# A change to a kernel

A Trainium2 kernel in raw Bass. Each change is traced through the code before it is run; then its result is given, and at the end why.

## The inputs

From the reference program:

~~~python
kernel_name = 'mk_gnn_resnorm_d1_gnn_r64_4ea468'
_drawn_inputs = setup_inputs
def setup_inputs(seed: int=0):
    np.random.seed(seed)
    _w = jnp.asarray
    def _rec_inputs():
        import jax
        import jax.numpy as jnp
        _gk = jax.random.key(seed)
        x = -8.776e-05 + 1 * jax.random.normal(jax.random.fold_in(_gk, 1), (100000, 256), jnp.float32)
        src = jax.random.randint(jax.random.fold_in(_gk, 2), (25000,), 0, 100000, jnp.int32)
        dst = jax.random.randint(jax.random.fold_in(_gk, 3), (25000,), 0, 100000, jnp.int32)
        _o = jnp.argsort(dst, stable=True)
        src = src[_o]
        dst = dst[_o]
        return (x, src, dst)
    x, src, dst = _rec_inputs()
    def _L0_gnn_setup():
        import jax, jax.numpy as jnp
        import numpy as np
        N_NODES = 20000
        N_EDGES = 5000
        D = 256
        N_LAYERS = 3
        BN_EPS = 1e-05
        key = jax.random.key(seed)
        ks = jax.random.split(key, 5)
        x = jax.random.normal(ks[0], (N_NODES, D), dtype=jnp.float32)
        src = jax.random.randint(ks[1], (N_EDGES,), 0, N_NODES)
        dst = jax.random.randint(ks[2], (N_EDGES,), 0, N_NODES)
        scale = 1.0 / np.sqrt(D)
        thetas = jax.random.normal(ks[3], (N_LAYERS, D, D), dtype=jnp.float32) * scale
        phis = jax.random.normal(ks[4], (N_LAYERS, D, D), dtype=jnp.float32) * scale
        gammas = jnp.ones((N_LAYERS, D), dtype=jnp.float32)
        betas = jnp.zeros((N_LAYERS, D), dtype=jnp.float32)
        return {'x': x, 'src': src, 'dst': dst, 'thetas': thetas, 'phis': phis, 'gammas': gammas, 'betas': betas}
    _L0_gnn_all = _L0_gnn_setup()
    _L0_gnn_in = {k: v for k, v in _L0_gnn_all.items() if k in ('thetas', 'phis', 'gammas', 'betas')}
    del _L0_gnn_all
    return {'x': x, 'src': src, 'dst': dst, 'L0_gnn_thetas': _L0_gnn_in['thetas'], 'L0_gnn_phis': _L0_gnn_in['phis'], 'L0_gnn_gammas': _L0_gnn_in['gammas'], 'L0_gnn_betas': _L0_gnn_in['betas']}
def setup_inputs(seed=0):
    import zlib
    import numpy as np
    out = dict(_drawn_inputs(seed))
    spreads = {'L0_gnn_gammas': (1.0, 0.2), 'L0_gnn_betas': (0.0, 0.1)}
    factors = {}
    for name, (base, spread) in spreads.items():
        noise = np.random.default_rng([zlib.crc32(name.encode()), seed]).standard_normal(out[name].shape)
        drawn = base * np.exp(spread * noise) if base else spread * noise
        out[name] = jnp.asarray(drawn.astype(out[name].dtype))
    for name, factor in factors.items():
        out[name] = (out[name] * factor).astype(out[name].dtype)
    return out
~~~

## The kernel

This version passes the check below. Parts that the changes do not touch are left out, as marked.

~~~python
import concourse.bass as bass
from concourse import mybir
from contextlib import ExitStack
def loop(engine, count, step, peeled=1):
    head = min(peeled, count - 1)
    for i in range(head):
        step(i, i == 0, False)
    if count - 1 > head:
        with engine.Fori(head, count - 1) as i:
            step(i, False, False)
    step(count - 1, count == 1, True)
class Chain:
    def __init__(self, engine, sem):
        self.engine, self.sem, self.base, self.count, self.per_step = engine, sem, 0, 0, None
    def step(self, i):
        if self.per_step is None and self.count:
            self.per_step = self.count
        self.base = 0 if self.per_step is None else i * self.per_step
        self.count = 0
    def mark(self, instruction):
        self.count += 1
        instruction.then_inc(self.sem, 1)
    def after(self):
        self.engine.wait_ge(self.sem, self.base + self.count)
def gnn_program(nc, x, src, dst, thetas, phis, gammas, betas, out):
    f32, i32 = mybir.dt.float32, mybir.dt.int32
# ... lines 27 to 30 left out
    P = 128
    N, D = x.shape
    E = src.shape[0]
    LAYERS = thetas.shape[0]
    KD = D // P
    EPS = 1e-5
    EP = -(-E // 1024) * 1024
    NT = EP // P
    TC = NT // 2
    G = 4
    GE = G * P
    STEPS = EP // (2 * GE)
    NG = 2 * STEPS
    LOW = 512
    LOW_BITS = 9
    HC = -(-(N + 1) // (2 * LOW))
# ... lines 47 to 53 left out
    BY_DVE = 2
    R = 6
# ... lines 56 to 65 stand in the diff
    sorted_meta = nc.dram_tensor("sorted_meta", (EP, 2), i32).ap()
    sorted_row = nc.dram_tensor("sorted_row", (EP + 2,), f32).ap()
    start_row = nc.dram_tensor("start_row", (EP,), bf16).ap()
# ... lines 69 to 75 stand in the diff
            return ctx.enter_context(nc.sbuf_tensor(name, shape, dt))
        def pb(name, shape, dt, ctx=whole):
            return ctx.enter_context(nc.psum_tensor(name, shape, dt))
        sort_signals, sorting_done = [], ExitStack()
        def signal(name):
            sort_signals.append(sorting_done.enter_context(nc.semaphore(name)))
            return sort_signals[-1]
        ident = sb("ident", [P, P], f32)
        ones = sb("ones", [P, P], f32)
        ones_bf = sb("ones_bf", [3, P], bf16)
        gat_src = sb("gat_src", [P, NT], i32)
        gat_dst = sb("gat_dst", [P, NT], i32)
        ask = sb("ask", [P, 2, G], i32)
# ... lines 89 to 94 stand in the diff
        bet = sb("bet", [P, KD, LAYERS], f32)
        sorting = ExitStack()
        with sorting:
# ... lines 98 to 109 left out
            with ExitStack() as ctx:
# ... lines 111 to 116 left out
                tp = [pb(f"tp{s}", [P, NT], f32, ctx) for s in range(2)]
# ... lines 118 to 127 left out
                with nc.Block() as block:
                    @block.sync
                    def _(sp):
# ... lines 131 to 156 left out
                    def _(pool):
# ... lines 158 to 178 left out
                    def _(dve):
# ... lines 180 to 198 left out
                    def _(pe):
                        pe.wait_ge(s_const, 1)
                        pe.wait_ge(s_rawf, 1)
                        for which in range(2):
                            for c in range(2):
                                last = nc.tensor.transpose(tp[which][:, c * TC:(c + 1) * TC], rawf[:, which, c, :], ident[0:TC, 0:TC])
                        last.then_inc(s_tp, 1)
# ... lines 206 to 211 left out
                base = sb("base", [HC, 2], f32, ctx)
# ... lines 213 to 224 left out
                        def step(i, first, last):
                            for b in range(2):
                                g = 2 * i + b
                                if not first:
                                    dve.wait_ge(hot_used, g - 1)
                                for j in range(G):
                                    t = G * g + j
                                    nc.vector.tensor_scalar(hot_high[:, b, j, :], iota_high[:], high_col[:, bass.ds(t, 1)], None, ALU.is_equal)
                                    ins = nc.vector.tensor_scalar(hot_low[:, b, j, :], iota_low[:], low_col[:, bass.ds(t, 1)], None, ALU.is_equal)
                                ins.then_inc(hot_ready, 1)
# ... lines 235 to 275 left out
                    def _(sp):
                        sp.wait_ge(s_table, 1)
                        sp.dma_start(position_table.rearrange("(c h l) o -> h c (l o)", c=2, l=LOW), table[:]).then_inc(s_stored, 16)
                        sp.wait_ge(s_stored, 16)
            with ExitStack() as ctx:
# ... lines 281 to 290 left out
                before = sb("before", [P, 2, G], f32, ctx)
# ... lines 292 to 302 left out
                with nc.Block() as block:
                    @block.sync
                    def _(sp):
                        def step(i, first, last):
                            for b in range(2):
                                g = 2 * i + b
                                if not first:
                                    sp.wait_ge(rows_ready, g - 1)
                                sp.dma_start(highs[:, b, :], high_row[bass.ds(g * GE, GE)].partition_broadcast(HC)).then_inc(highs_in[b], 16)
                                if not first:
                                    sp.wait_ge(keys_used, g - 1)
                                sp.dma_start(keys[:, b, :], src_row[bass.ds(g * GE, GE)].partition_broadcast(P)).then_inc(keys_in[b], 16)
                        loop(sp, STEPS, step)
# ... lines 316 to 381 left out
                    def _(dve):
# ... lines 383 to 430 left out
                    def _(pool):
                        def step(i, first, last):
                            for b in range(2):
                                g = 2 * i + b
                                pool.wait_ge(pos_ready, g + 1)
                                pool.nop(nofuse=True)
                                for j in range(G):
                                    nc.gpsimd.indirect_dma_start(sorted_meta[:, :], bass.IndirectOffsetOnAxis(ap=pos[:, b, j:j + 1], axis=0),
                                                                 row[:, b, j, :], None).then_inc(scattered[b], 16)
                        loop(pool, STEPS, step)
                        for b in range(2):
                            pool.wait_ge(scattered[b], 64 * STEPS)
                            pool.nop(nofuse=True)
# ... lines 444 to 449 left out
        def look_up(i, start=False):
            for b in range(2):
# ... lines 452 to 459 left out
                for j in range(G):
                    nc.gpsimd.indirect_dma_start(told[:, b, j:j + 1], None, position_table[:, :],
                                                 bass.IndirectOffsetOnAxis(ap=ask[:, b, j:j + 1], axis=0)).then_inc(pos_in[b], 16)
        layering = ExitStack()
        mask = sb("mask", [P, EP], bf16, layering)
        with ExitStack() as ctx:
# ... lines 466 to 468 left out
            nxt = sb("nxt", [TC, 2, P], f32, ctx)
            cols = sb("cols", [TC, 3, 2, P], f32, ctx)
# ... lines 471 to 476 stand in the diff
                                    "dst_cols")]
            m_in, row_out, shift_in, pens_out, mask_in = [whole.enter_context(nc.semaphore(n))
                                                          for n in ("m_in", "row_out", "shift_in", "pens_out", "mask_in")]
            with nc.Block() as block:
                @block.sync
                def _(sp):
# ... lines 483 to 485 left out
                    sp.dma_start(sorted_row[EP + 1:EP + 2].unsqueeze(0), edge[:, 1:2]).then_inc(row_out, 16)
                    sp.wait_ge(here_ready, 1)
                    sp.dma_start(sorted_row[1:EP + 1].rearrange("(c t p) -> t c p", c=2, p=P), here[:]).then_inc(row_out, 16)
# ... lines 489 to 498 left out
                def _(dve):
# ... lines 500 to 508 left out
                    nc.vector.tensor_copy(gat_dst[:], tp[1][:, :]).then_inc(dst_cols, 1)
# ... lines 510 to 514 left out
                    chain.mark(nc.vector.scalar_tensor_tensor(flag[:], here[:], float(N), nxt[:], ALU.is_ge, ALU.max))
                    chain.after()
# ... lines 517 to 524 stand in the diff
                        for c in range(2):
                            ins = nc.tensor.transpose(tp[s][:, c * TC:(c + 1) * TC], cols[:, s, c, :], ident[0:TC, 0:TC])
                        ins.then_inc(signal_, 1)
                    pe.wait_ge(dst_ready, 1)
                    turn(1, dst_turned)
                    pe.wait_ge(cols_ready, 1)
                    turn(0, tp_ready)
                    turn(2, tp_ready)
                @block.gpsimd
                def _(pool):
                    pool.wait_ge(dst_cols, 1)
                    for i in range(IN_MASKS):
                        look_up(i, i == 0)
        with nc.Block() as block:
            @block.gpsimd
            def _(pool):
                for spent in sort_signals:
                    pool.sem_clear(spent)
# ... lines 543 to 545 left out
        for layer in range(LAYERS):
            one = layer == 0
            more = layer < LAYERS - 1
            with ExitStack() as ctx:
                L = str(layer)
# ... lines 551 to 555 left out
                own = sb("own" + L, [P, 2, G, D], f32, ctx)
                idx = sb("idx" + L, [P, 2, 2, G], i32, ctx)
# ... lines 558 to 574 left out
                signals = [whole.enter_context(nc.semaphore(n + L)) for n in names]
                (idx_ready, j_turned, j_high, j_ready, i_high, i_ready, yz_ready, sum_ready,
                 agg_ready, sq_ready, row_turned, row_ready, s_dve) = signals[:13]
# ... lines 578 to 583 stand in the diff
                        def gather(i, first, last):
                            for b in range(2):
                                g = 2 * i + b
                                if layer == 1:
                                    pool.wait_ge(pos_kept, g + 1)
                                if not first:
# ... lines 590 to 595 stand in the diff
                                if one:
                                    ins = nc.gpsimd.tensor_copy(idx[:, b, 1, :], gat_src[:, bass.ds(G * g, G)])
                                ins.then_inc(idx_ready, 1)
                                pool.wait_ge(idx_ready, g + 1)
                                pool.nop(nofuse=True)
                                from_ = x if one else agg_rows[layer - 1]
                                for j in range(G):
                                    nc.gpsimd.indirect_dma_start(fresh[:, b, j, :], None, from_[:, :],
                                                                 bass.IndirectOffsetOnAxis(ap=idx[:, b, 0, j:j + 1], axis=0)).then_inc(j_in[b], 16)
                                if one:
                                    for j in range(G):
                                        nc.gpsimd.indirect_dma_start(own[:, b, j, :], None, x[:, :],
                                                                     bass.IndirectOffsetOnAxis(ap=idx[:, b, 1, j:j + 1], axis=0)).then_inc(i_in[b], 16)
# ... lines 609 to 625 left out
                    def _(sp):
                        sp.dma_start(w_raw[:, 0, :, :], thetas[layer].rearrange("(m o) i -> o m i", o=P)).then_inc(w_in, 16)
                        sp.dma_start(w_raw[:, 1, :, :], phis[layer].rearrange("(m o) i -> o m i", o=P)).then_inc(w_in, 16)
                        def load_pen(g, b):
                            sp.dma_start(pen[:, b, :], end_row[bass.ds(g * GE, GE)].unsqueeze(0)).then_inc(pen_in[b], 16)
                        def load_own(g, b):
# ... lines 632 to 640 stand in the diff
                        def store_cols(g, b):
# ... lines 642 to 644 left out
                        def step(i, first, last):
                            for b in range(2):
                                g = 2 * i + b
                                if not last:
                                    if not one:
                                        sp.wait_ge(i_full, g + 1)
# ... lines 651 to 656 stand in the diff
                                        store_rows(g - 2, b)
# ... lines 658 to 662 left out
                        for b in range(2):
# ... lines 664 to 669 stand in the diff
                        for s in range(2):
# ... lines 671 to 734 left out
                    def _(act):
# ... lines 736 to 778 left out
                    def _(dve):
# ... lines 780 to 835 left out
                        def link(ins):
                            n[0] += 1
                            ins.then_inc(s_dve, 1)
                            dve.wait_ge(s_dve, n[0])
# ... lines 840 to 844 left out
                        nc.vector.tensor_scalar(stat[:, 2, :], stat[:, 2, :], 0.0, EPS, ALU.max, ALU.add).then_inc(var_ready, 1)
# ... lines 846 to 848 left out
                        link(nc.vector.tensor_tensor(stat[:, 5, :], stat[:, 0, :], bn_a[:], ALU.mult))
# ... lines 850 to 867 stand in the diff
                              sb("sd" + kind, [P, 2, rows_], f32, ctx), sb("rstd" + kind, [P, 2, rows_], f32, ctx),
                              sb("shift" + kind, [P, 2, rows_], f32, ctx))
# ... lines 870 to 958 stand in the diff
                    for k in range(KD):
# ... lines 960 to 995 stand in the diff
                    def link(ins):
                        chain.mark(ins)
                        chain.after()
                    for k in range(KD):
                        ins = nc.vector.tensor_scalar(spread[:, k, :], ones[:], bn_b[:, k:k + 1], None, ALU.mult)
                    ins.then_inc(spread_ready, 1)
# ... lines 1002 to 1017 stand in the diff
                                dve.wait_ge(added_f, n + 1)
                            elif kind == "b" and r % 2 == 0:
                                dve.wait_ge(added_b, PAIRS * n + r // 2 + 1)
# ... lines 1021 to 1025 left out
                            ins = nc.vector.bn_aggr(aggr[0:np_, s, r, :], bstats[0:np_, s, r, :])
                        chain.mark(ins)
# ... lines 1028 to 1063 stand in the diff
                                                       bias=shift[0:np_, s, r:r + 1], scale=rstd[0:np_, s, r:r + 1])
                            if kind == "b" and r % 2:
# ... lines 1066 to 1129 stand in the diff
    import concourse.bacc as _bacc
    from concourse import mybir as _mybir
# ... lines 1132 to 1142 left out
~~~

## The check

Each version is built for the chip and then run in the instruction-level simulator with its race detector on. The run must end, and the outputs must be finite and agree with the reference within bounds. A version can fail by a data race, a semaphore race, a deadlock, NaN or inf, wrong values, a read of memory that it has not written, or a refusal by the build. The simulator fills memory that was never written with NaN and refuses most reads of bytes that still belong to an earlier tile.

## Change 1, to the kernel above

~~~diff
--- before.py
+++ after.py
@@ -56,10 +56,10 @@
     BLOCK_ROWS = P * R
     PAIRS = R // 2
     BLOCKS = N // BLOCK_ROWS
-    BLOCK_STEPS = BLOCKS // 4
     REST = N - BLOCKS * BLOCK_ROWS
     RR = max((r for r in range(2, R + 1, 2) if REST % r == 0 and REST // r <= P), default=0)
-    assert (REST == 0 or RR) and STEPS > 6 and BLOCK_STEPS > STEPS
+    assert (REST == 0 or RR) and STEPS > 6
+    assert R == 6 and all(((q * 171) >> 9) == q // 3 for q in range((N >> 8) + 1))
     src_row = nc.dram_tensor("src_row", (EP,), f32).ap()
     high_row = nc.dram_tensor("high_row", (EP,), f32).ap()
     position_table = nc.dram_tensor("position_table", (HIGHS * LOW, 1), i32).ap()
@@ -69,7 +69,7 @@
     end_row = nc.dram_tensor("end_row", (EP,), bf16).ap()
     agg_rows = [nc.dram_tensor(f"agg_rows{l}", (EP + 1, D), f32).ap() for l in range(LAYERS - 1)]
     agg_cols = [nc.dram_tensor(f"agg_cols{l}", (NG, P, KD * GE), f32).ap() for l in range(LAYERS)]
-    done_rows = nc.dram_tensor("done_rows", (EP, D), f32).ap()
+    own_rows = nc.dram_tensor("own_rows", (NG, P, G * D), f32).ap()
     whole = ExitStack()
     with whole:
         def sb(name, shape, dt, ctx=whole):
@@ -89,6 +89,7 @@
         told = sb("told", [P, 2, G], i32)
         gat_pos = sb("gat_pos", [P, NT], i32)
         put_src = sb("put_src", [P, NT], i32)
+        need = sb("need", [P, NG], i32)
         bn_a = sb("bn_a", [P, KD], f32)
         bn_b = sb("bn_b", [P, KD], f32)
         gam = sb("gam", [P, KD, LAYERS], f32)
@@ -471,6 +472,7 @@
             flag = sb("flag", [TC, 2, P], f32, ctx)
             pen = sb("pen", [TC, 2, 2, P], bf16, ctx)
             edge = sb("edge", [1, 2], f32, ctx)
+            third = sb("third", [P, NG], i32, ctx)
             tp = [pb(f"tq{s}", [P, NT], f32, ctx) for s in range(3)]
             (here_ready, edge_ready, pens_ready, cols_ready, tp_ready, s_dve, dst_ready, dst_turned, dst_cols) = [
                 signal(n) for n in ("here_ready", "edge_ready", "pens_ready", "cols_ready", "tp_ready", "s_dve4", "dst_ready", "dst_turned",
@@ -517,8 +519,16 @@
                     nc.vector.tensor_scalar(pen[:, 1, :, :], flag[:], END_PENALTY, None, ALU.mult).then_inc(pens_ready, 1)
                     nc.vector.scalar_tensor_tensor(cols[:, 2, :, :], flag[:], SKIP, here[:], ALU.mult, ALU.add).then_inc(cols_ready, 1)
                     dve.wait_ge(tp_ready, 2)
-                    for s, to in ((0, gat_src), (2, put_src)):
-                        nc.vector.tensor_copy(to[:], tp[s][:, :])
+                    nc.vector.tensor_copy(put_src[:], tp[2][:, :])
+                    chain.mark(nc.vector.tensor_copy(gat_src[:], tp[0][:, :]))
+                    chain.after()
+                    chain.mark(nc.vector.tensor_single_scalar(third[:], gat_src[:].rearrange("p (g j) -> p g j", j=G)[:, :, G - 1], 8, ALU.logical_shift_right))
+                    chain.after()
+                    chain.mark(nc.vector.tensor_scalar(third[:], third[:], 171.0, None, ALU.mult))
+                    chain.after()
+                    chain.mark(nc.vector.tensor_single_scalar(third[:], third[:], 9, ALU.logical_shift_right))
+                    chain.after()
+                    nc.vector.tensor_scalar(need[:], third[:], 1.0, None, ALU.add)
                 @block.tensor
                 def _(pe):
                     def turn(s, signal_):
@@ -578,6 +588,7 @@
                 i_turned, (j_full, i_full) = (signals[13], (None, None)) if one else (None, signals[13:])
                 j_in, i_in, pen_in, agg_out, row_out = [[whole.enter_context(nc.semaphore(f"{n}{b}_{L}")) for b in range(2)]
                                                         for n in ("j_in", "i_in", "pen_in", "agg_out", "row_out")]
+                own_out = [whole.enter_context(nc.semaphore(f"own_out{b}")) for b in range(2)] if one else None
                 with nc.Block() as block:
                     @block.gpsimd
                     def _(pool):
@@ -590,6 +601,7 @@
                                     pool.wait_ge(j_turned, g - 1)
                                     if one:
                                         pool.wait_ge(i_turned, g - 1)
+                                        pool.wait_ge(own_out[b], 16 * i)
                                     pool.nop(nofuse=True)
                                 cols = gat_dst if one else gat_pos
                                 ins = nc.gpsimd.tensor_copy(idx[:, b, 0, :], cols[:, bass.ds(G * g, G)])
@@ -632,9 +644,16 @@
                             if not one:
                                 sp.dma_start(own[:, b, :, :].rearrange("p a d -> p (a d)"),
                                              agg_cols[layer - 1][bass.ds(g, 1), :, :].rearrange("a p f -> p (a f)")).then_inc(i_in[b], 16)
+                        def store_own(g, i, b):
+                            sp.wait_ge(i_in[b], 64 * i + 64)
+                            sp.dma_start(own_rows[bass.ds(g, 1), :, :].rearrange("a p f -> p (a f)"),
+                                         own[:, b, :, :].rearrange("p a d -> p (a d)")).then_inc(own_out[b], 16)
                         for b in range(2):
                             load_own(b, b)
                             load_pen(b, b)
+                        if one:
+                            for b in range(2):
+                                store_own(b, 0, b)
                         def store_rows(g, b):
                             sp.wait_ge(row_ready, g + 1)
                             sp.dma_start(agg_rows[layer][bass.ds(g * GE, GE), :].rearrange("(a p) d -> p a d", p=P), rows[:, b, :, :]).then_inc(row_out[b], 16)
@@ -651,6 +670,8 @@
                                         load_own(g + 2, b)
                                     sp.wait_ge(yz_ready, 2 * g + 2)
                                     load_pen(g + 2, b)
+                                    if one:
+                                        store_own(g + 2, i + 1, b)
                                 if not (first and b == 0):
                                     store_cols(g - 1, 1 - b)
                                     if more and not first:
@@ -664,6 +685,8 @@
                             if more:
                                 sp.wait_ge(row_out[b], 16 * STEPS)
                             sp.wait_ge(agg_out[b], 16 * STEPS)
+                            if one:
+                                sp.wait_ge(own_out[b], 16 * STEPS)
                     @block.tensor
                     def _(pe):
                         pe.wait_ge(w_in, 32 * (layer + 1))
@@ -850,18 +873,23 @@
                         nc.vector.tensor_tensor(bn_b[:], bet[:, :, layer], stat[:, 5, :], ALU.subtract)
         layering.close()
         with ExitStack() as ctx:
+            NX = 7
+            SLOTS = 35
+            PUTS = 8
+            AHEAD = 10
+            last_block = BLOCKS + (1 if REST else 0) - 1
+            shapes = [(P, R)] * BLOCKS + ([(REST // RR, RR)] if REST else [])
+            after_block = [(g + 1) * (last_block + 1) // SLOTS - 1 for g in range(SLOTS)]
+            groups_after = [[g for g in range(SLOTS) if after_block[g] == n] for n in range(last_block + 1)]
+            late_groups = range(SLOTS, NG)
             spread = sb("spread", [P, KD, P], f32, ctx)
-            base_row = sb("base_row", [P, 2, D], f32, ctx)
             base_part = sb("base_part", [P, 3, 2, D], bf16, ctx)
-            base_left = sb("base_left", [P, 2, 2, D], f32, ctx)
             base3 = sb("base3", [P, 2, D], bf16, ctx)
-            xin = sb("xin", [P, 4, R, D], f32, ctx)
-            xout = sb("xout", [P, 4, R, D], f32, ctx)
+            xb = sb("xb", [P, NX, R, D], f32, ctx)
+            slot = sb("slot", [P, SLOTS, G, D], f32, ctx)
             own = sb("own_f", [P, 2, KD, GE], f32, ctx)
-            act_cols = sb("act_cols", [P, 2, KD, GE], f32, ctx)
-            xs = sb("xs", [P, 2, G, D], f32, ctx)
-            yf = sb("yf", [P, 2, G, D], f32, ctx)
-            idx = sb("idx_f", [P, 2, G], i32, ctx)
+            base_row = slot[:, SLOTS - 1, 0:2, :]
+            base_left = [slot[:, SLOTS - 2, 2 * h:2 * h + 2, :] for h in range(2)]
             work = {}
             for kind, rows_ in (("b", R), ("f", G)):
                 work[kind] = (sb("bstats" + kind, [P, 2, rows_, 6], f32, ctx), sb("aggr" + kind, [P, 2, rows_, 2], f32, ctx),
@@ -870,89 +898,89 @@
             sum_ps = [pb(f"sum_ps{s}", [P, R, D], f32, ctx) for s in range(2)]
             fin_ps = pb("fin_ps", [P, G, D], f32, ctx)
             names = ("spread_ready", "spread_turned", "base_ready", "s_dve", "added_b", "added_f", "aggr_b", "aggr_f", "sd_b", "sd_f",
-                     "norm_b", "norm_f", "y_b", "y_f", "act_ready", "idx_ready")
+                     "norm_b", "norm_f", "y_b", "y_f", "act_ready", "stored")
             (spread_ready, spread_turned, base_ready, s_dve, added_b, added_f, aggr_b, aggr_f, sd_b, sd_f,
-             norm_b, norm_f, y_b, y_f, act_ready, idx_ready) = [whole.enter_context(nc.semaphore(n + "_o")) for n in names]
-            x_in, out_done = [[whole.enter_context(nc.semaphore(f"{n}{k}")) for k in range(4)] for n in ("x_in", "out_done")]
-            own_in, xs_in, done_out = [[whole.enter_context(nc.semaphore(f"{n}{b}_o")) for b in range(2)]
-                                       for n in ("own_in", "xs_in", "done_out")]
+             norm_b, norm_f, y_b, y_f, act_ready, stored) = [whole.enter_context(nc.semaphore(n + "_o")) for n in names]
+            x_in, out_done = [[whole.enter_context(nc.semaphore(f"{n}{k}")) for k in range(NX)] for n in ("x_in", "out_done")]
+            own_in = [whole.enter_context(nc.semaphore(f"own_in{b}_o")) for b in range(2)]
+            slot_in = [whole.enter_context(nc.semaphore(f"slot_in{b}_o")) for b in range(AHEAD)]
+            put = [whole.enter_context(nc.semaphore(f"put{b}")) for b in range(PUTS)]
             x_blocks = x[0:BLOCKS * BLOCK_ROWS, :].rearrange("(n p r) d -> n p (r d)", p=P, r=R)
             out_blocks = out[0:BLOCKS * BLOCK_ROWS, :].rearrange("(n p r) d -> n p (r d)", p=P, r=R)
-            tail = [(P, R)] * (BLOCKS - 4 * BLOCK_STEPS) + ([(REST // RR, RR)] if REST else [])
-            def stages(engine, step, tail_step, edges_over=lambda: None):
-                step(0, True, False, True, True)
-                with engine.Fori(1, STEPS - 1) as i:
-                    step(i, False, False, True, True)
-                step(STEPS - 1, False, False, True, False)
-                edges_over()
-                if BLOCK_STEPS - 1 > STEPS:
-                    with engine.Fori(STEPS, BLOCK_STEPS - 1) as i:
-                        step(i, False, False, False, False)
-                step(BLOCK_STEPS - 1, False, True, False, False)
-                for k in range(len(tail)):
-                    tail_step(k)
+            def rows_of(g):
+                if SLOTS <= g < SLOTS + NX:
+                    return xb[:, (last_block + 1 + g - SLOTS) % NX, 0:G, :]
+                return slot[:, g if g < SLOTS else g - SLOTS - NX, :, :]
+            def block_of(rows_, blocks, n):
+                return blocks[n, :, :] if n < BLOCKS else rows_[N - REST:N, :].rearrange("(p r) d -> p (r d)", r=RR)
+            def buffer_of(n):
+                np_, r_ = shapes[n]
+                return xb[0:np_, n % NX, 0:r_, :].rearrange("p r d -> p (r d)")
             with nc.Block() as block:
                 @block.sync
                 def _(sp):
-                    def load(i, k, np_=P, r_=R):
-                        if np_ == P and r_ == R:
-                            from_ = x_blocks[bass.ds(4 * i + k, 1), :, :].rearrange("a p f -> p (a f)")
+                    def load(n):
+                        sp.dma_start(buffer_of(n), block_of(x, x_blocks, n)).then_inc(x_in[n % NX], 16)
+                    def store(n):
+                        sp.wait_ge(y_b, PAIRS * (n + 1))
+                        sp.dma_start(block_of(out, out_blocks, n), buffer_of(n)).then_inc(out_done[n % NX], 16)
+                    def credit(n):
+                        sp.wait_ge(out_done[n % NX], 16 * (n // NX) + 16)
+                        sp.sem_inc(stored, 1)
+                    def load_cols(g):
+                        if g >= 2:
+                            sp.wait_ge(added_f, g - 1)
+                        sp.dma_start(own[:, g % 2, :, :].rearrange("p k f -> p (k f)"), agg_cols[LAYERS - 1][g, :, :]).then_inc(own_in[g % 2], 16)
+                    def load_rows(g):
+                        if g == SLOTS - 2:
+                            sp.wait_ge(base_ready, 1)
+                        if g >= SLOTS + NX:
+                            before = g - SLOTS - NX
+                            sp.wait_ge(put[before % PUTS], 64 * (before // PUTS) + 64)
+                        sp.dma_start(rows_of(g).rearrange("p a d -> p (a d)"), own_rows[g, :, :]).then_inc(slot_in[g % AHEAD], 16)
+                    for n in range(NX - 2):
+                        load(n)
+                        if n < 2:
+                            load_cols(n)
+                            load_rows(n)
+                    for n in range(last_block + 1):
+                        store(n)
+                        if n >= 2:
+                            credit(n - 2)
+                        if n + NX - 2 <= last_block:
+                            load(n + NX - 2)
                         else:
-                            from_ = x[N - REST:N, :].rearrange("(p r) d -> p (r d)", r=RR)
-                        sp.dma_start(xin[0:np_, k, 0:r_, :].rearrange("p r d -> p (r d)"), from_).then_inc(x_in[k], 16)
-                    def load_own(g, b):
-                        sp.dma_start(own[:, b, :, :].rearrange("p k f -> p (k f)"),
-                                     agg_cols[LAYERS - 1][bass.ds(g, 1), :, :].rearrange("a p f -> p (a f)")).then_inc(own_in[b], 16)
-                    def store(i, k, np_=P, r_=R):
-                        sp.wait_ge(y_b, PAIRS * (4 * i + k + 1))
-                        if np_ == P and r_ == R:
-                            to = out_blocks[bass.ds(4 * i + k, 1), :, :].rearrange("a p f -> p (a f)")
-                        else:
-                            to = out[N - REST:N, :].rearrange("(p r) d -> p (r d)", r=RR)
-                        sp.dma_start(to, xout[0:np_, k, 0:r_, :].rearrange("p r d -> p (r d)")).then_inc(out_done[k], 16)
-                    for b in range(2):
-                        load_own(b, b)
-                    for k in range(4):
-                        load(0, k)
-                    def store_group(g, b):
-                        sp.wait_ge(y_f, g + 1)
-                        sp.dma_start(done_rows[bass.ds(g * GE, GE), :].rearrange("(a p) d -> p a d", p=P), yf[:, b, :, :]).then_inc(done_out[b], 16)
-                    def step(i, first, last, edges, ahead):
-                        for k in range(4):
-                            b = k // 2
-                            g = 2 * i + b
-                            if not last or k < len(tail):
-                                sp.wait_ge(added_b, PAIRS * (4 * i + k + 1))
-                                load(i + 1, k, *(tail[k] if last else ()))
-                            if k % 2 and ahead:
-                                sp.wait_ge(act_ready, g + 1)
-                                load_own(g + 2, b)
-                            if k or not first:
-                                store(i if k else i - 1, (k - 1) % 4)
-                            if k % 2 == 0 and edges and (k or not first):
-                                store_group(g - 1, 1 - b)
-                        if last:
-                            store(i, 3)
-                    stages(sp, step, lambda k: store(BLOCK_STEPS, k, *tail[k]), lambda: store_group(NG - 1, 1))
-                    for k in range(4):
-                        sp.wait_ge(out_done[k], 16 * (BLOCK_STEPS + (k < len(tail))))
-                    for b in range(2):
-                        sp.wait_ge(done_out[b], 16 * STEPS)
+                            load_rows(SLOTS + n + NX - 3 - last_block)
+                        for g in groups_after[n]:
+                            if 0 < g and g + 1 < SLOTS:
+                                load_cols(g + 1)
+                                load_rows(g + 1)
+                    load_cols(SLOTS)
+                    for n in (last_block - 1, last_block):
+                        credit(n)
+                        load_rows(SLOTS + n + NX - 1 - last_block)
+                    load_cols(SLOTS + 1)
+                    for g in range(SLOTS + NX, NG):
+                        load_rows(g)
+                        load_cols(g - NX + 2)
+                    for g in range(NG - NX + 2, NG):
+                        load_cols(g)
                 @block.gpsimd
                 def _(pool):
-                    def step(i, first, last):
-                        for b in range(2):
-                            g = 2 * i + b
-                            if not first:
-                                pool.wait_ge(added_f, g - 1)
-                                pool.nop(nofuse=True)
-                            nc.gpsimd.tensor_copy(idx[:, b, :], gat_src[:, bass.ds(G * g, G)]).then_inc(idx_ready, 1)
-                            pool.wait_ge(idx_ready, g + 1)
-                            pool.nop(nofuse=True)
-                            for j in range(G):
-                                nc.gpsimd.indirect_dma_start(xs[:, b, j, :], None, x[:, :],
-                                                             bass.IndirectOffsetOnAxis(ap=idx[:, b, j:j + 1], axis=0)).then_inc(xs_in[b], 16)
-                    loop(pool, STEPS, step)
+                    for g in range(NG):
+                        needed = pool.value_load(need[P - 1:P, g:g + 1], min_val=1, max_val=last_block + 1)
+                        pool.wait_ge(y_f, g + 1)
+                        pool.wait_ge(stored, needed)
+                        if g >= PUTS:
+                            pool.wait_ge(put[g % PUTS], 64 * (g // PUTS))
+                        pool.nop(nofuse=True)
+                        for j in range(G):
+                            t = G * g + j
+                            nc.gpsimd.indirect_dma_start(out[:, :], bass.IndirectOffsetOnAxis(ap=put_src[:, t:t + 1], axis=0),
+                                                         rows_of(g)[:, j, :], None, bounds_check=N - 1, oob_is_err=False).then_inc(put[g % PUTS], 16)
+                    for b in range(PUTS):
+                        pool.wait_ge(put[b], 64 * len(range(b, NG, PUTS)))
+                        pool.nop(nofuse=True)
                 @block.tensor
                 def _(pe):
                     pe.wait_ge(spread_ready, 1)
@@ -960,36 +988,35 @@
                         ins = nc.tensor.matmul(fin_ps[:, 0, k * P:(k + 1) * P], spread[:, k, :], ident[:], start=True, stop=True)
                     ins.then_inc(spread_turned, 1)
                     pe.wait_ge(base_ready, 1)
-                    def add_block(i, k, np_, r_, start):
-                        n = 4 * i + k
-                        pe.wait_ge(x_in[k], 16 * i + 16)
+                    def add_block(n):
+                        np_, r_ = shapes[n]
+                        pe.wait_ge(x_in[n % NX], 16 * (n // NX) + 16)
                         for q in range(0, r_, 2):
-                            if not start:
+                            if n >= 2:
                                 pe.wait_ge(y_b, PAIRS * (n - 2) + q // 2 + 1)
-                            to = sum_ps[k % 2][0:np_, q:q + 2, :].rearrange("p r d -> p (r d)")
-                            nc.tensor.matmul(to, ident[0:np_, 0:np_], xin[0:np_, k, q:q + 2, :].rearrange("p r d -> p (r d)"), start=True, stop=False)
+                            to = sum_ps[n % 2][0:np_, q:q + 2, :].rearrange("p r d -> p (r d)")
+                            nc.tensor.matmul(to, ident[0:np_, 0:np_], xb[0:np_, n % NX, q:q + 2, :].rearrange("p r d -> p (r d)"), start=True, stop=False)
                             ins = nc.tensor.matmul(to, ones_bf[0:3, 0:np_], base3[0:3, :, :].rearrange("p r d -> p (r d)"), start=False, stop=True)
                             ins.then_inc(added_b, 1 if q + 2 < r_ else PAIRS - q // 2)
-                    def add_group(i, b, start):
-                        g = 2 * i + b
-                        pe.wait_ge(xs_in[b], 64 * i + 64)
+                    def add_group(g):
+                        pe.wait_ge(slot_in[g % AHEAD], 16 * (g // AHEAD) + 16)
                         pe.wait_ge(act_ready, g + 1)
-                        if not start:
+                        if g:
                             pe.wait_ge(y_f, g)
                         for q in range(0, G, 2):
                             nc.tensor.matmul(fin_ps[:, q:q + 2, :].rearrange("p r d -> p (r d)"), ident[:],
-                                             xs[:, b, q:q + 2, :].rearrange("p r d -> p (r d)"), start=True, stop=False)
+                                             rows_of(g)[:, q:q + 2, :].rearrange("p r d -> p (r d)"), start=True, stop=False)
                             for j in (q, q + 1):
                                 for k in range(KD):
-                                    ins = nc.tensor.matmul(fin_ps[:, j, k * P:(k + 1) * P], act_cols[:, b, k, j * P:(j + 1) * P], ident[:],
+                                    ins = nc.tensor.matmul(fin_ps[:, j, k * P:(k + 1) * P], own[:, g % 2, k, j * P:(j + 1) * P], ident[:],
                                                            start=False, stop=(j == q + 1 and k == KD - 1))
                         ins.then_inc(added_f, 1)
-                    def step(i, first, last, edges, ahead):
-                        for k in range(4):
-                            add_block(i, k, P, R, first and k < 2)
-                            if k % 2 and edges:
-                                add_group(i, k // 2, first and k == 1)
-                    stages(pe, step, lambda k: add_block(BLOCK_STEPS, k, *tail[k], False))
+                    for n in range(last_block + 1):
+                        add_block(n)
+                        for g in groups_after[n]:
+                            add_group(g)
+                    for g in late_groups:
+                        add_group(g)
                 @block.vector
                 def _(dve):
                     chain = Chain(dve, s_dve)
@@ -1002,16 +1029,15 @@
                     dve.wait_ge(spread_turned, 1)
                     for r in range(2):
                         link(nc.vector.tensor_scalar(base_row[:, r, :], fin_ps[:, 0, :], 0.0, None, ALU.max))
-                    link(nc.vector.tensor_copy(base_part[:, 0, :, :], base_row[:]))
-                    link(nc.vector.tensor_tensor(base_left[:, 0, :, :], base_row[:], base_part[:, 0, :, :], ALU.subtract))
-                    link(nc.vector.tensor_copy(base_part[:, 1, :, :], base_left[:, 0, :, :]))
-                    link(nc.vector.tensor_tensor(base_left[:, 1, :, :], base_left[:, 0, :, :], base_part[:, 1, :, :], ALU.subtract))
-                    link(nc.vector.tensor_copy(base_part[:, 2, :, :], base_left[:, 1, :, :]))
+                    link(nc.vector.tensor_copy(base_part[:, 0, :, :], base_row))
+                    link(nc.vector.tensor_tensor(base_left[0], base_row, base_part[:, 0, :, :], ALU.subtract))
+                    link(nc.vector.tensor_copy(base_part[:, 1, :, :], base_left[0]))
+                    link(nc.vector.tensor_tensor(base_left[1], base_left[0], base_part[:, 1, :, :], ALU.subtract))
+                    link(nc.vector.tensor_copy(base_part[:, 2, :, :], base_left[1]))
                     link(nc.vector.tensor_scalar(base3[:], base_part[:, 0, :, :], ident[:, 0:1], None, ALU.mult))
                     link(nc.vector.scalar_tensor_tensor(base3[:], base_part[:, 1, :, :], ident[:, 1:2], base3[:], ALU.mult, ALU.add))
                     nc.vector.scalar_tensor_tensor(base3[:], base_part[:, 2, :, :], ident[:, 2:3], base3[:], ALU.mult, ALU.add).then_inc(base_ready, 1)
-                    set_up = chain.count
-                    def factors(kind, n, s, ps, aggr_, sd_, y_, norm_, np_, r_, base):
+                    def factors(kind, n, s, ps, aggr_, sd_, y_, norm_, np_, r_):
                         bstats, aggr, sd, rstd, shift = work[kind]
                         for r in range(r_):
                             if kind == "f" and r == 0:
@@ -1028,36 +1054,28 @@
                         chain.after()
                         nc.vector.tensor_scalar(sd[0:np_, s, 0:r_], aggr[0:np_, s, 0:r_, 1], EPS, None, ALU.add).then_inc(aggr_, 1)
                         dve.wait_ge(sd_, n + 1)
-                        if base:
+                        if n >= 2:
                             dve.wait_ge(y_, PAIRS * (n - 1) if kind == "b" else n - 1)
                         chain.mark(nc.vector.reciprocal(rstd[0:np_, s, 0:r_], sd[0:np_, s, 0:r_]))
                         chain.after()
                         nc.vector.scalar_tensor_tensor(shift[0:np_, s, 0:r_], aggr[0:np_, s, 0:r_, 0], -1.0, rstd[0:np_, s, 0:r_],
                                                        ALU.mult, ALU.mult).then_inc(norm_, 1)
-                    def of_block(i, k, np_, r_, start):
-                        factors("b", 4 * i + k, k % 2, sum_ps[k % 2], aggr_b, sd_b, y_b, norm_b, np_, r_, not start)
-                    def of_group(i, b, start):
-                        factors("f", 2 * i + b, b, fin_ps, aggr_f, sd_f, y_f, norm_f, P, G, not start)
-                    MARKS = 3
-                    def step(i, first, last, edges, ahead):
-                        chain.base = set_up + MARKS * (6 * i if edges else 6 * STEPS + 4 * (i - STEPS))
-                        chain.count = 0
-                        for k in range(4):
-                            of_block(i, k, P, R, first and k < 2)
-                            if k % 2 and edges:
-                                of_group(i, k // 2, first)
-                    def tail_step(k):
-                        chain.base, chain.count = set_up + MARKS * (6 * STEPS + 4 * (BLOCK_STEPS - STEPS) + k), 0
-                        of_block(BLOCK_STEPS, k, *tail[k], False)
-                    stages(dve, step, tail_step)
+                    def of_block(n):
+                        factors("b", n, n % 2, sum_ps[n % 2], aggr_b, sd_b, y_b, norm_b, *shapes[n])
+                    def of_group(g):
+                        factors("f", g, g % 2, fin_ps, aggr_f, sd_f, y_f, norm_f, P, G)
+                    for n in range(last_block + 1):
+                        of_block(n)
+                        for g in groups_after[n]:
+                            of_group(g)
+                    for g in late_groups:
+                        of_group(g)
                 @block.scalar
                 def _(act):
-                    def normalise(kind, n, s, ps, to, aggr_, sd_, norm_, np_, r_, freed):
+                    def normalise(kind, n, s, ps, to, aggr_, sd_, norm_, np_, r_):
                         _, _, sd, rstd, shift = work[kind]
                         act.wait_ge(aggr_, n + 1)
                         nc.scalar.activation(sd[0:np_, s, 0:r_], sd[0:np_, s, 0:r_], ACT.Sqrt).then_inc(sd_, 1)
-                        if freed:
-                            act.wait_ge(*freed)
                         act.wait_ge(norm_, n + 1)
                         for r in range(r_):
                             ins = nc.scalar.activation(to[0:np_, r, :], ps[0:np_, r, :], ACT.Identity,
@@ -1066,64 +1084,25 @@
                                 ins.then_inc(y_b, 1 if r + 1 < r_ else PAIRS - r // 2)
                         if kind == "f":
                             ins.then_inc(y_f, 1)
-                    def activate(g, i, b):
-                        act.wait_ge(own_in[b], 16 * i + 16)
+                    def activate(g):
+                        act.wait_ge(own_in[g % 2], 16 * (g // 2) + 16)
                         for k in range(KD):
-                            ins = nc.scalar.activation(act_cols[:, b, k, :], own[:, b, k, :], ACT.Relu, bias=bn_b[:, k:k + 1], scale=bn_a[:, k:k + 1])
+                            ins = nc.scalar.activation(own[:, g % 2, k, :], own[:, g % 2, k, :], ACT.Relu, bias=bn_b[:, k:k + 1], scale=bn_a[:, k:k + 1])
                         ins.then_inc(act_ready, 1)
-                    for b in range(2):
-                        activate(b, 0, b)
-                    def of_block(i, k, np_, r_):
-                        n = 4 * i + k
-                        freed = None if isinstance(i, int) and i == 0 else (out_done[k], 16 * i)
-                        normalise("b", n, k % 2, sum_ps[k % 2], xout[:, k, :, :], aggr_b, sd_b, norm_b, np_, r_, freed)
-                    def step(i, first, last, edges, ahead):
-                        for k in range(4):
-                            of_block(i, k, P, R)
-                            if k % 2 and edges:
-                                b = k // 2
-                                g = 2 * i + b
-                                normalise("f", g, b, fin_ps, yf[:, b, :, :], aggr_f, sd_f, norm_f, P, G, None if first else (done_out[b], 16 * i))
-                                if ahead:
-                                    activate(g + 2, i + 1, b)
-                    stages(act, step, lambda k: of_block(BLOCK_STEPS, k, *tail[k]))
-        with ExitStack() as ctx:
-            SLOTS = max(n for n in range(2, 6) if NG % n == 0)
-            yo = sb("yo", [P, SLOTS, G, D], f32, ctx)
-            idx = sb("idx_p", [P, SLOTS, G], i32, ctx)
-            idx_ready = whole.enter_context(nc.semaphore("idx_ready_p"))
-            yo_in, put = [[whole.enter_context(nc.semaphore(f"{n}{b}_p")) for b in range(SLOTS)] for n in ("yo_in", "put")]
-            with nc.Block() as block:
-                @block.sync
-                def _(sp):
-                    def step(i, first, last):
-                        for b in range(SLOTS):
-                            g = SLOTS * i + b
-                            if not first:
-                                sp.wait_ge(put[b], 64 * i)
-                                sp.nop(nofuse=True)
-                                sp.wait_ge(yo_in[b], 16 * i)
-                            sp.dma_start(yo[:, b, :, :], done_rows[bass.ds(g * GE, GE), :].rearrange("(a p) d -> p a d", p=P)).then_inc(yo_in[b], 16)
-                    loop(sp, NG // SLOTS, step)
-                @block.gpsimd
-                def _(pool):
-                    def step(i, first, last):
-                        for b in range(SLOTS):
-                            g = SLOTS * i + b
-                            if not first:
-                                pool.wait_ge(put[b], 64 * i)
-                                pool.nop(nofuse=True)
-                            nc.gpsimd.tensor_copy(idx[:, b, :], put_src[:, bass.ds(G * g, G)]).then_inc(idx_ready, 1)
-                            pool.wait_ge(idx_ready, g + 1)
-                            pool.wait_ge(yo_in[b], 16 * i + 16)
-                            pool.nop(nofuse=True)
-                            for j in range(G):
-                                nc.gpsimd.indirect_dma_start(out[:, :], bass.IndirectOffsetOnAxis(ap=idx[:, b, j:j + 1], axis=0),
-                                                             yo[:, b, j, :], None, bounds_check=N - 1, oob_is_err=False).then_inc(put[b], 16)
-                    loop(pool, NG // SLOTS, step)
-                    for b in range(SLOTS):
-                        pool.wait_ge(put[b], 64 * (NG // SLOTS))
-                        pool.nop(nofuse=True)
+                    def of_block(n):
+                        normalise("b", n, n % 2, sum_ps[n % 2], xb[:, n % NX, :, :], aggr_b, sd_b, norm_b, *shapes[n])
+                    def of_group(g):
+                        normalise("f", g, g % 2, fin_ps, rows_of(g), aggr_f, sd_f, norm_f, P, G)
+                    activate(0)
+                    for n in range(last_block + 1):
+                        of_block(n)
+                        for g in groups_after[n]:
+                            of_group(g)
+                            activate(g + 1)
+                    for g in late_groups:
+                        of_group(g)
+                        if g + 1 < NG:
+                            activate(g + 1)
 _INS = ['x', 'src', 'dst', 'L0_gnn_thetas', 'L0_gnn_phis', 'L0_gnn_gammas', 'L0_gnn_betas']
 def kernel(**inputs):
     import numpy as _np
~~~

### Trace

1. The diff, in order.
 - Constants: `BLOCK_STEPS` goes, and an assert on the 171/512 division appears.
 - DRAM: `own_rows (NG, P, G*D)` replaces `done_rows`.
 - Lookup phase: `need [P, NG]` and `third` are new, with five DVE operations on `gat_src`.
 - Layer 0: `own_out[b]`, `store_own` and a new pool wait.
 - Output phase: the buffers become `xb` (7 blocks), `slot` (35 groups) and an in-place `own`. The semaphores become `slot_in` (10), `put` (8) and `stored`. All loops are unrolled, and the scatter moves into the phase.
 - The last phase (`yo`, `idx_p`) is removed.

2. Constants. EP=25600, NT=200, STEPS=25, NG=50, BLOCKS=130, REST=160. RR: 160/4=40≤128, while 6 does not divide, so RR=4. `last_block`=130, and its shape is (40,4). The assert covers q≤390. The excess q(171/512−1/3) is at most 0.254, below 1/3, so it holds.

3. Does the output phase fit? Bytes per partition:
 - xb 7·6·256·4=43008, slot 35·4096=143360, own 8192.
 - spread 1024, base_part 3072, base3 1024, work 528+352=880. Sum 200560.
 - Printed long-lived tiles: ident 512, ones 512, ones_bf 256, four index tiles 3200, ask and told 64, need 200, bn/gam/bet 64. That is 4808.

 The total is 205368. The Trainium skill's SBUF page gives about 208 KiB usable, so about 7,400 bytes remain. PSUM: two `sum_ps` of 3 banks and `fin_ps` of 2 banks make 8, as before.

4. `need`. The operand is `gat_src[...][:, :, G-1]`, 50 int32 at step 4. The shift by 8 is raw bits. 390·171=66690 is exact in fp32. Shift 9, then +1, gives 1..131. Each step is followed by `chain.after()`. The last write is unmarked, but its reader is in a later Block. Row P-1, tile G-1 is the group's last sorted position, hence its largest row. The value `gat_src` takes on padding is in a left-out line. It matters for groups 48 and 49 only, and step 9 returns to it.

5. Layer 0. `store_own(g, i, b)` waits `i_in[b] >= 64*i+64`. Four gathers of 16 make 64. Can gathers of step i+1 fill that count? Pool waits `own_out[b] >= 16*(i+1)` before them, and that needs store i, which itself follows the wait. So the count is exact, and the overwrite of `own[b]` is ordered too. Stores: i=0 in the prelude, 1..24 in `if not last`, so 25 per b, matching `16 * STEPS`.

 Cycle? SP at group g waits for gather g+2. That gather needs groups up to g turned, which `yz_ready >= 2g+2` already implies, and the store of g, issued earlier. No later store on SP is needed by the printed pool lines. The prelude waits only on gathers that pool issues freely. The end wait plus the Block end order `own_rows` before its reads.

6. Block ring. SP preloads 0..4. At n it stores n, credits n-2 and loads n+5 into buffer (n-2)%7. At n=0 and 1, buffers 5 and 6 are fresh. At n=2, `credit(0)` waits `out_done[0] >= 16`, then block 7 loads. At n=125 block 130 loads into buffer 4, after `credit(123)`. ACT writes `xb` in place: DVE waited on `added_b` for all pairs before `norm_b`, so PE's reads are over. Block 130 gives `y_b` increments 1 and 2, total 3, so `PAIRS*(n+1)` is met. One load and one store per semaphore are in flight.

7. Group loads. Groups 0 and 1 load in the prelude, and g=1..33 load g+1, giving 2..34. n=126..130 load `SLOTS+n+4-130` = 35..39. The pair after the loop loads 40 and 41. The last loops load 42..49. Group 35 uses xb[5], last held by block 124, and `credit(124)` has just run. Group 39 follows `credit(128)`, 40 `credit(129)`, 41 `credit(130)`. Groups 42..49 reuse slots 0..7 after `put[0..7] >= 64`. Pool issues group 8 only after waiting `put[0] >= 64`, so that count means group 0 alone.

 `slot_in[g%10]`: can group 44 be in flight with 34? `load_cols(36)` waits `added_f >= 35`, so PE has consumed 34 before `load_rows(44)`. For 49, `load_cols(43)` waits 42, so 39 is consumed. Group 43 against 33: block 130's `y_b` follows group 33 on ACT. All closed.

8. `base_row` lies in slot 34 and `base_left` in slot 33. `load_rows(33)` waits `base_ready`, and 34 loads later on the same queue. `base_ready` comes after linked DVE operations that read both. They are DVE-written before use.

9. Columns and cycles. `load_cols(g)` waits `added_f >= g-1`, so `own[g%2]` is free. All of 0..49 load: 34 at n=126, 35, 36, then 37..44, then 45..49. ACT runs `activate(35)` after group 34. SP reaches `load_cols(35)` after `y_b >= 393`, which precedes group 34 on ACT, and `added_f >= 34`. `activate(37)` needs `load_rows(42)`, hence scatter 0, which needs `y_f >= 1` and `stored >= need[0]`, about 3. No cycle.

 Could a padded group have too small a `need`? Group 42 and later load after `credit(130)`, and slot_in, added_f, norm_f and y_f lead to pool. So groups 48 and 49 are ordered after every block store whatever `need` says.

10. Scatter against block stores, both into `out`. Rows in group g are at most its last row r, in block r//768. `stored >= r//768+1` means blocks 0..r//768 were credited in order after completion, so any row overlap is ordered. Non-end rows carry SKIP and are dropped by `bounds_check=N - 1`. Other blocks may still be in flight, on disjoint rows. A detector taking the whole of `out` for an indirect write would object. The printed lines do not decide that, and the Trainium skill does not say; the bytes do not overlap.

11. Pool's source rows follow `y_f`, and `put_src` was written Blocks earlier. `value_load` reads partition 127 of `need`, range 1..131 as bounded. Final waits: 7 uses for put[0] and put[1], 6 for the others, 50 in all.

12. DVE drops the `chain.base` settings. The chain now counts statically from zero, and three marks per call agree with its waits. rstd and shift reuse is held by `y_b >= 3(n-1)` or `y_f >= n-1` for n≥2. `fin_ps` reuse waits `y_f >= g`, and `sum_ps` waits per pair as before.

13. No fault was found. The riskiest new access is the scatter into `out` while block stores run, closed by `pool.wait_ge(stored, needed)` after `credit`. What remains is the detector's view of it and the builder's handling of 50 value loads. The forecast is a pass.

Verdict before the run: it passes the check (chance of passing: 77 in 100).

### Result

The version passed the check. It also gave the right result on a Trainium2 chip.

## Why change 1 passed

A near version failed with a semaphore race:

~~~text
SemaphoreRace: PE (I-8856) waits for semaphore $137 slot_in0_o >= 288, which can be met by SP (I-5773) (incremented it to 288) and also by SP (I-5778) (incremented it to 304): on hardware the wait may pass after either.
~~~

From that version to this one:

~~~diff
--- before.py
+++ after.py
@@ -877,4 +877,5 @@
             SLOTS = 35
             PUTS = 8
+            AHEAD = 10
             last_block = BLOCKS + (1 if REST else 0) - 1
             shapes = [(P, R)] * BLOCKS + ([(REST // RR, RR)] if REST else [])
@@ -902,5 +903,6 @@
              norm_b, norm_f, y_b, y_f, act_ready, stored) = [whole.enter_context(nc.semaphore(n + "_o")) for n in names]
             x_in, out_done = [[whole.enter_context(nc.semaphore(f"{n}{k}")) for k in range(NX)] for n in ("x_in", "out_done")]
-            own_in, slot_in = [[whole.enter_context(nc.semaphore(f"{n}{b}_o")) for b in range(2)] for n in ("own_in", "slot_in")]
+            own_in = [whole.enter_context(nc.semaphore(f"own_in{b}_o")) for b in range(2)]
+            slot_in = [whole.enter_context(nc.semaphore(f"slot_in{b}_o")) for b in range(AHEAD)]
             put = [whole.enter_context(nc.semaphore(f"put{b}")) for b in range(PUTS)]
             x_blocks = x[0:BLOCKS * BLOCK_ROWS, :].rearrange("(n p r) d -> n p (r d)", p=P, r=R)
@@ -936,5 +938,5 @@
                             before = g - SLOTS - NX
                             sp.wait_ge(put[before % PUTS], 64 * (before // PUTS) + 64)
-                        sp.dma_start(rows_of(g).rearrange("p a d -> p (a d)"), own_rows[g, :, :]).then_inc(slot_in[g % 2], 16)
+                        sp.dma_start(rows_of(g).rearrange("p a d -> p (a d)"), own_rows[g, :, :]).then_inc(slot_in[g % AHEAD], 16)
                     for n in range(NX - 2):
                         load(n)
@@ -998,5 +1000,5 @@
                             ins.then_inc(added_b, 1 if q + 2 < r_ else PAIRS - q // 2)
                     def add_group(g):
-                        pe.wait_ge(slot_in[g % 2], 16 * (g // 2) + 16)
+                        pe.wait_ge(slot_in[g % AHEAD], 16 * (g // AHEAD) + 16)
                         pe.wait_ge(act_ready, g + 1)
                         if g:
~~~

The riskiest place is the count on `slot_in`. SP loads group rows well ahead of PE. In the printed SP loop, group 34 is loaded at n=126, after group 35, and group 36 at n=127, while PE adds group 34 only after block 130.

With two semaphores, groups 34 and 36 share `slot_in[0]`. PE's wait for 34 is 16*17+16=288, and the next load raises the count to 304. The near version's message names exactly these two values. Nothing between the two loads waits for group 34 to be consumed, or for its load to complete. The Trainium skill's DMA page gives the chip side: with two DMAs in flight on one semaphore, early completions of the later one can fill the earlier one's count.

With `AHEAD = 10`, sharers are ten groups apart. After the block loop, `load_cols(35)` waits `added_f >= 34`, so at most groups 34..41 are unread. Then `load_cols(36)` waits `added_f >= 35`, and each later `load_rows(g)` follows a `load_cols` that waits for one more group. At most 8 loads stay unread, fewer than ten.

The scatter into `out` is held by `pool.wait_ge(stored, needed)`, raised only after `credit` has seen each block's store complete.

The trace in hindsight. The forecast was right. Step 7 decided it: it asked whether sharers of `slot_in[g%10]` could be in flight together, and closed the pairs 44/34, 49/39 and 43/33. The recount even gives a stronger wait before group 44, `added_f >= 37`, from `load_cols(38)`. One count is off, without bearing on the verdict: step 1 gives five DVE operations for `need`, where the diff adds four (shift, multiply, shift, add) after the copy into `gat_src`, which was there before.

Step 10 left open how the detector sees the indirect scatter into `out`, and step 13 the 50 value loads; the passing run settles both for this input. Step 4 left the left-out padding value of `gat_src` open. Step 9 tested only a `need` that is too small; one above 131 lies outside the `value_load` bound and is more than `stored` ever counts. Row 100000 gives 390, then 130, then 131, just in range, if padding is N.

To carry over. When a change lets a queue prefetch further ahead, count how many loads can be issued before the consumer has passed the oldest one, and check that loads that share a completion semaphore and are waited for one by one lie at least that many apart, or that the later one is issued only after the earlier one has completed.
